# A change to a kernel

A Trainium2 kernel in raw Bass. Each change is traced through the code before it is run; then its result is given, and at the end why.

## The inputs

From the reference program:

~~~python
kernel_name = 'mk_cond_resid_d4_seqx_r4_9c0c0f'
~~~

The reference program's inputs, by name, type and shape:

~~~text
x: float32 [32, 64, 512]
itok_B_1_198: int32 [32]
itok_B_0_3: int32 [32]
itok_B_0_6: int32 [32]
itok_Bx257_0_4111: int32 [32, 257]
itok_B_37_3939: int32 [32]
L0_cond_weights: float32 [200, 64, 64]
L1_cond_W_base: float32 [512, 512]
L1_cond_Wt: float32 [512, 512]
L1_cond_A: float32 [4, 16, 512]
L1_cond_B_w: float32 [4, 512, 16]
L1_cond_Wp: float32 [512, 512]
L1_cond_scaling: float32 [4]
L2_cond_W: float32 [512, 512]
L2_cond_A: float32 [8, 16, 512]
L2_cond_Bm: float32 [8, 512, 16]
L2_cond_scalings: float32 [8]
L3_cond_Wq: float32 [512, 512]
L3_cond_Wk: float32 [256, 512]
L3_cond_Wv: float32 [256, 512]
L3_cond_Wo: float32 [512, 512]
L3_cond_q_norm_scale: float32 [64]
L3_cond_k_norm_scale: float32 [64]
L3_cond_k_blocks: float32 [4112, 4, 16, 64]
L3_cond_v_blocks: float32 [4112, 4, 16, 64]
~~~

## The kernel

This version passes the check below. Parts that the changes do not touch are left out, as marked.

~~~python
from contextlib import ExitStack
import numpy as np
import concourse.bass as bass
from concourse import mybir
F32 = mybir.dt.float32
F32R = mybir.dt.float32r
ARENA = 26880
I32 = mybir.dt.int32
U32 = mybir.dt.uint32
ALU = mybir.AluOpType
ACT = mybir.ActivationFunctionType
AX = mybir.AxisListType
NB, T, D, HD = 32, 64, 512, 64
NPAIR = 16
# ... lines 15 to 19 left out
RS, RP, RT, RW = 4, 4, 4, 4
# ... lines 21 to 43 left out
def _banks():
    front = [(("d12", 0), 4), (("u12",), 3), (("d12", 1), 5), (("d12", 2), 6), (("d12", 3), 7)]
    front += [(("x1", 0, fc), fc) for fc in range(4)] + [(("u1",), 4), (("vt",), 5), (("v12",), 6), (("vu",), 7)]
    for G in range(NG):
        front += [(("z1", G), 4), (("z2", G), 5)]
        if G == 2:
            front += [(("win",), 6)]
        if G == 3:
            front += [(("winT",), 6)]
        front += [(("x3", G, o), o) for o in range(4)]
        if G == 1:
            front += [(("io",), 4), (("spA",), 6), (("spB",), 7), (("bw",), 5)]
        for p in range(4 * G, 4 * G + 4):
            front += [(("kv", p), 4 + p % 4)]
            if p == 5:
                front += [(("kill",), 3)]
# ... lines 60 to 69 stand in the diff
        turned += [("pt", 4 * b), ("pt", 4 * b + 1)]
        if b % 2 == 1 and b + 1 < NB:
            turned += [("qt", b // 2 + 1)]
        turned += [("pt", 4 * b + 2), ("pt", 4 * b + 3)]
    table, times = {}, [0] * 8
# ... lines 75 to 81 stand in the diff
            times[bank] += 1
    return table
SEMS = (
    "x1", "u1", "vt", "d12", "u12", "v12", "vu", "z1", "z2", "x3", "kv", "q", "qt", "io", "bw", "kill", "win", "winT",
# ... lines 86 to 96 stand in the diff
    with ctx:
        S = {name: ctx.enter_context(nc.semaphore("s_" + name)) for name in SEMS}
        def sb(name, shape, dt=F32):
            return ctx.enter_context(nc.sbuf_tensor(name, shape, dt))
        psum = [ctx.enter_context(nc.psum_tensor(f"ps{i}", [128, 512], F32)) for i in range(8)]
        PS = _banks()
        def at_(*key):
            return psum[PS[key][0]]
        def bank(*key):
            return S[f"b{PS[key][0]}"]
        def out_of(*key):
            return S[f"b{PS[key][0]}"], PS[key][1] + 1
# ... lines 109 to 120 left out
        ident = c("ident")
        x3T = sb("x3T", [128, 4, 2048])
# ... lines 123 to 132 left out
        yy = sb("yy", [128, 512])
        t1 = sb("t1", [128, 512])
        t2 = sb("t2", [128, 512])
        ss = sb("ss", [128, 4, 8])
        gg = sb("gg", [128, 4, 2, 32])
        nt = sb("nt", [128, 2, 512])
        nq = sb("nq", [128, 2, 512])
# ... lines 140 to 144 left out
        inw = sb("inw", [128, 16], U32)
        base = nc.sbuf_base
        sb("arena", [128, ARENA])
        def place(name, where, shape, dt=F32):
            n = int(np.prod(shape[1:]))
            assert where + n <= ARENA, name
            return nc.alloc_sbuf_tensor_at(name, shape, dt, offset=base + 4 * where)
        def halves(name, where, shape):
            n = int(np.prod(shape[1:]))
            return place(name + "h", where, shape, F32R), place(name + "l", where + n, shape, F32R)
        d12 = halves("d12", 0, [128, 4, 512])
        x1 = halves("x1", 4096, [128, 4, 512])
        x3 = halves("x3", 8192, [128, 4, 512])
        wkv = halves("wkv", 12288, [128, 4, 512])
        u1 = halves("u1", 16384, [128, 4, 128])
        u12 = halves("u12", 17408, [128, 4, 128])
        v12 = halves("v12", 18432, [128, 512])
        vu = halves("vu", 19456, [128, 128])
        v2 = halves("v2", 19712, [128, 512])
        zs = place("zs", 20736, [128, 512], F32R)
# ... lines 165 to 171 stand in the diff
        Pp = place("Pp", 8192, [128, RP, 448])
        Sp = place("Sp", 9984, [128, RS, 320])
        Fo = place("Fo", 11264, [128, 2, 512])
        PT = place("PT", 12288, [128, RT, 384])
        oTd = halves("oT", 13824, [128, 2, 2, 2, 128])
        qraw = [place("qraw" + n, at, [128, 512]) for n, at in zip("abcd", (7680, 15872, 21632, 22144))]
        ks = place("ks", 16384, [128, 2, 2, 640])
        KVn = place("KVn", 18944, [128, 4, 512])
        mask = place("mask", 20992, [128, 2, 320])
# ... lines 181 to 185 left out
        wkr = slot(0)
        wqr = slot(2)
# ... lines 188 to 197 left out
        E = tmp[0:32, 0:672].rearrange("p (i b) -> p i b", b=32)
# ... lines 199 to 205 left out
        rows = tmp[0:32, 1664:1920]
        win = tmq[0:32, 1344:1664]
        wine = tmq[0:32, 1664:1984]
# ... lines 209 to 227 left out
        PAIRS = range(NPAIR)
        KJ = [("k", p, 8 * (p // 4) + p % 4) for p in PAIRS]
        QJ = [("q", p, 8 * (p // 4) + p % 4 + 4) for p in PAIRS]
        LATE = (12, 13, 14, 15)
        def late_part(b):
            a, part_ = divmod(b - 2, 4)
            return (LATE[a], part_) if 0 <= a < 4 else (None, 0)
# ... lines 235 to 237 left out
        ALL = slice(None)
        def part(t, *ix):
            return tuple(a[ix] for a in t)
# ... lines 241 to 243 left out
        def _(pe):
            mm, tr = nc.tensor.matmul, nc.tensor.transpose
            def empty(*key):
                b, n = PS[key]
                if n:
                    pe.wait_ge(S[f"b{b}"], n)
                return psum[b]
            def three(ps, w, x, start, stop):
                mm(ps, w[1], x[0], start=start, stop=False)
                mm(ps, w[0], x[1], start=False, stop=False)
                return mm(ps, w[0], x[0], start=False, stop=stop)
# ... lines 255 to 280 left out
            def products():
# ... lines 282 to 290 left out
                for i in range(4):
                    C = slice(i * 128, i * 128 + 128)
# ... lines 293 to 295 left out
            def products_low():
                pe.wait_ge(*out_of("vt"))
# ... lines 298 to 305 left out
            def ranks(G):
                ps = empty("z1", G)
                if G == 0:
                    pe.wait_ge(*out_of("u1"))
                for k in range(4):
                    pe.wait_ge(*out_of("x1", G, k))
# ... lines 312 to 314 left out
                if G == 0:
                    pe.wait_ge(*out_of("u12"))
                for k in range(4):
                    three(ps[:, :], part(u12, ALL, k, ALL), part(x1, ALL, k, ALL), k == 0, False)
            def ranks_low(G):
# ... lines 320 to 324 left out
                mm(ps[:, :], vu[0][:, :], zs[:, :], start=False, stop=True).then_inc(S["z2"])
            def dense(G, o, beside=()):
                C = slice(o * 128, o * 128 + 128)
                if G == 0 and o == 0:
                    pe.wait_ge(*out_of("d12", 3))
# ... lines 330 to 334 left out
            def first(G, o):
                C = slice(o * 128, o * 128 + 128)
# ... lines 337 to 339 left out
                mm(ps[:, :], v12[1][:, C], zs[:, :], start=False, stop=False)
                mm(ps[:, :], v12[0][:, C], zs[:, :], start=False, stop=False)
            def second(G, o):
                C = slice(o * 128, o * 128 + 128)
                if o == 0:
                    if G == 0:
                        pe.wait_ge(S["v2c"], 1)
                    pe.wait_ge(S["z2c"], G + 1)
                three(at_("x3", G, o)[:, :], part(v2, ALL, C), part(z2, ALL, ALL), False, True).then_inc(S["x3"])
            def kv(p):
# ... lines 350 to 359 stand in the diff
                ps = empty("q", p)
                for k in range(4):
                    ins = three(ps[:, :], part(x3, ALL, k, C), part(wq, ALL, k, ALL), k == 0, k == 3)
                ins.then_inc(S["q"])
            def qt(p):
                pe.wait_ge(S[f"ql{p % 2}"], 16 * (p // 2 + 1))
                ps = empty("qt", p)
                for gp in range(2):
                    for h in range(2):
                        o = ps[:, gp * 256:(gp + 1) * 256].rearrange("p (b h t) -> p h b t", b=2, h=2)[:, h]
                        ins = tr(o, ql[:, p % 2, h * 256 + gp * 128:h * 256 + gp * 128 + 128], ident)
                ins.then_inc(S["qt"])
            def index_old():
                pe.wait_ge(S["rows"], 1)
# ... lines 374 to 377 left out
            def index_spread():
                pe.wait_ge(S["E"], 1)
# ... lines 380 to 385 left out
                mm(ps[0:32, 8:9], E[:, 20, :], ones[:, 0:1], start=True, stop=True).then_inc(S["bw"])
            def index_kill():
                pe.wait_ge(S["cross"], 1)
# ... lines 389 to 392 left out
                mm(ps[0:32, 16:32], CB[:, 128:160], vB, start=False, stop=True).then_inc(S["kill"])
            def index_win():
                pe.wait_ge(S["alive"], 1)
                ps = empty("win")
                for i in range(21):
                    mm(ps[0:32, i * 16:(i + 1) * 16], MA[:, i * 32:(i + 1) * 32], VA[:, :], start=True, stop=False)
                    ins = mm(ps[0:32, i * 16:(i + 1) * 16], MB[:, i * 32:(i + 1) * 32], VB[:, :], start=False, stop=True)
# ... lines 400 to 402 left out
            def index_winT():
                pe.wait_ge(S["wine"], 1)
                i32 = c("ident", 0, 32)[:, 0:32]
                ps = empty("winT")
                for j in range(2):
# ... lines 408 to 415 stand in the diff
            products_low()
            for G in range(NG):
                ranks(G)
                beside = iter(index_win() if G == 2 else ())
                if G == 3:
# ... lines 421 to 434 left out
                if G == 0:
                    pe.wait_ge(S["wkv"], 1)
# ... lines 437 to 440 left out
                    kv(p)
                    if p == 5:
                        index_kill()
                if G < NG - 1:
                    layer0(G + 1)
# ... lines 446 to 451 stand in the diff
                for c_ in range(2):
                    pe.wait_ge(S[f"patch{p % RO}{h}{c_}"], 16 * (p // RO + 1))
                if h == 0:
                    pe.wait_ge(S[f"new{p % 4}"], 16 * (p // 4 + 1))
                for gp in range(2):
                    ps = empty("kt", b, gp)
                    for c_ in range(2):
                        ins = tr(ps[:, c_ * 128:(c_ + 1) * 128], KVo[:, p % RO, h * 2 + c_, gp * 128:(gp + 1) * 128], ident)
                    if h == 0:
                        ins = tr(ps[:, 256:384], KVn[:, p % 4, gp * 128:(gp + 1) * 128], ident)
                    ins.then_inc(S["kt"])
            def scores(j):
                b, gp = j // 2, j % 2
                p, h = b // 2, b % 2
                if j % 4 == 0:
                    pe.wait_ge(*out_of("qt", p))
                pe.wait_ge(*out_of("kt", b, gp))
                ps = (empty("s", 2 * j), empty("s", 2 * j + 1))
                C = slice(gp * 256 + h * 128, gp * 256 + h * 128 + 128)
                for g2, R in enumerate((slice(0, 64), slice(64, 128))):
                    mm(ps[g2][:, 0:320], qT[R, p % RQ, C], ks[R, p % 2, gp, h * 320:h * 320 + 320], start=True,
                       stop=True).then_inc(S["s"])
            def turn(j):
                a = 64 - 64 * (j // 2 % 2)
                for n in (2 * j, 2 * j + 1):
                    pe.wait_ge(S["norm"], n + 1)
# ... lines 478 to 481 left out
            def values(j):
                b, gp = j // 2, j % 2
                p, h = b // 2, b % 2
                ps = empty("o", b) if gp == 0 else at_("o", b)
                for n in (2 * j, 2 * j + 1):
                    pe.wait_ge(*out_of("pt", n))
                old_v = [KVo[:, p % RO, h * 2 + c_, 256:512] for c_ in range(2)]
                new_v = [KVn[:, p % 4, 256:512]]
                for c_, val in enumerate(new_v + old_v if h else old_v + new_v):
                    for g2 in range(2):
                        g = 2 * gp + g2
                        ins = mm(ps[g2 * 64:g2 * 64 + 64, gp * 128:gp * 128 + 128], val[:, g * 64:g * 64 + 64],
# ... lines 494 to 508 stand in the diff
                for i, j in ((1, 0), (0, 1), (0, 0)):
# ... lines 510 to 521 stand in the diff
                if 0 < b < NB:
                    scores(2 * b + 1)
                if b + 1 < NB:
                    keys(b + 1)
                p, u = pair_out(b)
# ... lines 527 to 534 stand in the diff
                    qt(b // 2 + 1)
                if now:
                    turn(2 * b + 1)
        @block.scalar
        def _(act):
            copy = nc.scalar.copy
            def x1c(G):
                for fc in range(4):
                    act.wait_ge(S["x1"], 4 * G + fc + 1)
                    copy(x1[0][:, fc, :], at_("x1", G, fc)[:, :]).then_inc(S["x1h"])
            def square(kind, p, i):
                w = 256 if kind == "k" else 512
                act.wait_ge(S["kv" if kind == "k" else "q"], p + 1)
                if i >= 2:
                    act.wait_ge(S["ssum"], i - 1)
                nc.scalar.square(sq[:, i % 2, 0:w], at_("kv" if kind == "k" else "q", p)[:, 0:w]).then_inc(S["sq"])
            def aside(p):
                act.wait_ge(S["q"], p + 1)
                copy(qraw[p - LATE[0]][:, :], at_("q", p)[:, :]).then_inc(bank("q", p))
            def root(kind, p, i):
                act.wait_ge(S["ssum"], i + 1)
                r = ss[:, i % 4, 0:4 if kind == "k" else 8]
                nc.scalar.activation(r, r, ACT.Sqrt, bias=c("eps")).then_inc(S["root"])
            def new_v(p):
                act.wait_ge(S["turned"], p + 1)
                if p >= 2:
                    act.wait_ge(S[f"n{p % 2}"], 16 * (p // 2))
                copy(nt[:, p % 2, 256:512], at_("kv", p)[:, 256:512]).then_inc(bank("kv", p))
            for i in range(4):
                act.wait_ge(S["d12"], i + 1)
                copy(d12[0][:, i, :], at_("d12", i)[:, :]).then_inc(S["d12h"])
            act.wait_ge(S["u12"], 1)
            copy(u12[0][:, :, :].rearrange("p a b -> p (a b)"), at_("u12")[:, :]).then_inc(S["u12h"])
            x1c(0)
            act.wait_ge(S["u1"], 1)
            copy(u1[0][:, :, :].rearrange("p a (b n) -> p a b n", b=2), twice("u1")).then_inc(S["u1h"])
            act.wait_ge(S["wkr"], 16)
            for k in range(4):
                copy(wkv[0][:, k, :], wkr[:, k, :]).then_inc(S["wkvh"])
            act.wait_ge(S["wqr"], 16)
            for k in range(4):
                copy(wq[0][:, k, :], wqr[:, k, :]).then_inc(S["wqh"])
            act.wait_ge(S["ang"], 1)
            nc.scalar.activation(sc[:, 0, :], sq[:, 0, :], ACT.Sin)
# ... lines 579 to 591 stand in the diff
                    root(*KJ[p])
                    new_v(p)
                if G == NG - 1:
                    break
                x1c(G + 1)
                square(*QJ[4 * G])
                for p in range(4 * G, 4 * G + 4):
                    root(*QJ[p])
# ... lines 600 to 616 stand in the diff
                act.wait_ge(S["kt"], 2 * b + gp + 1)
                if p >= 2:
                    act.wait_ge(S["s"], 8 * (p - 2) + 6 + 2 * gp)
                first, last = ((0, 384), (384, 640))[h]
                copy(ks[:, p % 2, gp, first:last], at_("kt", b, gp)[:, 0:last - first]).then_inc(bank("kt", b, gp))
            def turned_p(m):
# ... lines 623 to 626 left out
                copy(PT[:, m % RT, :], at_("pt", m)[:, 0:384]).then_inc(bank("pt", m))
            def exponent(n):
                act.wait_ge(*out_of("s", n))
                if n == 0:
                    act.wait_ge(S["pzero"], 1)
                if n >= RP:
                    act.wait_ge(S["pt"], n - RP + 1)
                nc.scalar.activation(Pp[:, n % RP, 64:384], Sp[:, n % RS, :], ACT.Exp, bias=nmx[:, n:n + 1],
                                     scale=-1.0, accum_out=sm[:, n:n + 1]).then_inc(S["exp"])
            def high_o(b):
                act.wait_ge(S["pv"], 2 * b + 2)
                if b >= 4:
                    act.wait_ge(S["f"], b // 2 - 1)
# ... lines 640 to 647 stand in the diff
                if now:
                    exponent(4 * b)
                    exponent(4 * b + 1)
                if past:
                    high_o(b - 1)
                if now:
                    exponent(4 * b + 2)
                    exponent(4 * b + 3)
                if b + 1 < NB:
                    kth(b + 1, 0)
# ... lines 658 to 661 left out
                if u == 1:
# ... lines 663 to 665 left out
                    copy(Fo[:, p % 2, :], at_("f", p)[:, :]).then_inc(bank("f", p))
# ... lines 667 to 671 left out
        def _(dve):
# ... lines 673 to 678 left out
            def step(ins):
                dve.wait_ge(S["vstep"], mark(ins))
# ... lines 681 to 687 left out
            v.memset(nt[:, 0, :], 1.0).then_inc(S["plain"])
            def with_identity(k):
                o1, o2 = (raw[:, k, k * 128:(k + 1) * 128] for raw in (d1r, d2r))
# ... lines 691 to 693 left out
                v.tensor_tensor(o2, o2, ident, ALU.add).then_inc(S["d12i"])
# ... lines 695 to 700 left out
            v.tensor_tensor(w0i[:, :], w0i[:, :], cint("c").to_broadcast([128, 16]), ALU.add).then_inc(S["w0i"])
            v.tensor_tensor(ti[:, 2:3], ti[:, 0:1], cint("b257"), ALU.add).then_inc(S["ti"])
# ... lines 703 to 714 left out
            def blockdiag(G):
# ... lines 716 to 718 left out
                for h in range(2):
                    a = slice(h * 64, h * 64 + 64)
                    idb = c("ident", h * 64, h * 64 + 64)[:, a]
                    ins = v.tensor_tensor(w0[a, G % 2, :, a], stage(G)[a, :, :],
# ... lines 723 to 726 left out
            def x1l(G):
                for fc in range(4):
                    dve.wait_ge(S["x1h"], 4 * G + fc + 1)
                    low_half(x1, (ALL, fc, ALL), at_("x1", G, fc)[:, :]).then_inc(bank("x1", G, fc))
            def lows(high, t, raw):
                for k in range(4):
                    dve.wait_ge(S[high], k + 1)
                    ins = v.tensor_tensor(t[1][:, k, :], raw[:, k, :], t[0][:, k, :], ALU.subtract)
# ... lines 735 to 741 left out
            def angles():
                ang = t1[:, :].rearrange("p (a d) -> p a d", a=16)
# ... lines 744 to 760 left out
                v.tensor_copy(nmx[:, 0:1], dst[:, 0:1]).then_inc(S["ang"])
# ... lines 762 to 774 left out
            v.tensor_copy(v1T[:, :, :].rearrange("p a (b n) -> p a b n", b=2), twice("vt")).then_inc(bank("vt"))
            dve.wait_ge(S["u1h"], 1)
            u = [t[:, :, :].rearrange("p a (b n) -> p a b n", b=2) for t in u1]
            v.tensor_tensor(u[1], twice("u1"), u[0], ALU.subtract).then_inc(bank("u1"))
# ... lines 779 to 782 left out
            v.tensor_tensor(v2[1][:, :], v2r, v2[0][:, :], ALU.subtract).then_inc(S["v2c"])
            def scaled_halves(key, cols, t, sem):
                dve.wait_ge(S[key], 1)
                v.tensor_scalar(t1[:, 0:cols], at_(key)[:, 0:cols], f("s1"), None, ALU.mult).then_inc(bank(key))
                dve.wait_ge(*out_of(key))
                step(v.tensor_copy(t[0][:, :], t1[:, 0:cols]))
                v.tensor_tensor(t[1][:, :], t1[:, 0:cols], t[0][:, :], ALU.subtract).then_inc(S[sem])
                dve.wait_ge(S[sem], 1)
            def cache_rows():
# ... lines 792 to 796 left out
                v.tensor_tensor(E, blkf.unsqueeze(2).to_broadcast([32, 21, 32]),
                                c("ident", 0, 32)[:, 0:32].unsqueeze(1).to_broadcast([32, 21, 32]), ALU.mult).then_inc(S["E"])
# ... lines 799 to 801 left out
                v.tensor_copy(kvf, rf).then_inc(S["rows"])
# ... lines 803 to 809 left out
            def match():
                dve.wait_ge(S["bw"], 1)
                v.tensor_copy(bwA, at_("bw")[:, 0:1])
                v.tensor_copy(bwB, at_("bw")[0:32, 8:9]).then_inc(bank("bw"))
                dve.wait_ge(*out_of("bw"))
                a, b_ = at_("spA"), at_("spB")
                v.tensor_scalar(MA[:, 0:320], a[:, 0:320], bwA, None, ALU.is_equal)
                v.tensor_scalar(MB[:, 0:320], a[0:32, 0:320], bwB, None, ALU.is_equal).then_inc(bank("spA"))
                v.tensor_scalar(MA[:, 320:672], b_[:, 0:352], bwA, None, ALU.is_equal)
                v.tensor_scalar(MB[:, 320:672], b_[0:32, 0:352], bwB, None, ALU.is_equal).then_inc(S["spread"])
                v.scalar_tensor_tensor(CA, b_[:, 192:352], bwA, c("la"), ALU.is_equal, ALU.mult).then_inc(S["spread"])
                v.scalar_tensor_tensor(CB, b_[0:32, 192:352], bwB, c("lb", 0, 32), ALU.is_equal, ALU.mult).then_inc(bank("spB"))
                dve.wait_ge(*out_of("spB"))
                v.tensor_copy(kvf, rf).then_inc(S["cross"])
            def survive():
# ... lines 825 to 827 left out
                v.tensor_scalar(tB, ps[0:32, 16:32], 0.0, None, ALU.is_equal).then_inc(bank("kill"))
                dve.wait_ge(*out_of("kill"))
# ... lines 830 to 832 left out
                v.tensor_tensor(VB[:, :], tB, gB, ALU.mult).then_inc(S["alive"])
            def winners():
# ... lines 835 to 840 left out
                v.scalar_tensor_tensor(wine, win, -1.0, wine, ALU.add, ALU.add).then_inc(S["wine"])
            def indices():
# ... lines 843 to 846 left out
                v.tensor_copy(inw[0:64, :], pr[:, 0, :]).then_inc(S["inw"])
                v.tensor_copy(inw[64:128, :], pr[:, 1, :]).then_inc(bank("winT"))
            def masked_rank(s, G, mk):
                dve.wait_ge(S[s], G + 1)
                v.tensor_tensor(t1[:, :].rearrange("p (b t) -> p b t", b=8),
                                at_(s, G)[:, :].rearrange("p (b t) -> p b t", b=8),
                                mk[:, 8 * G:8 * G + 8].unsqueeze(2).to_broadcast([128, 8, 64]), ALU.mult).then_inc(bank(s, G))
                dve.wait_ge(*out_of(s, G))
            def z1c(G):
                masked_rank("z1", G, mk1)
                step(v.tensor_copy(zs[:, :], t1[:, :]))
                v.tensor_tensor(zs[64:128, :], t1[64:128, :], zs[64:128, :], ALU.subtract).then_inc(S["z1c"])
            def z2c(G):
                masked_rank("z2", G, mk2)
                step(v.tensor_copy(z2[0][:, :], t1[:, :]))
                v.tensor_tensor(z2[1][:, :], t1[:, :], z2[0][:, :], ALU.subtract).then_inc(S["z2c"])
            def scaled(nh, src, r):
                w = nh * 64
                return v.tensor_tensor(yy[:, 0:w].rearrange("p (h d) -> p h d", d=64), src[:, 0:w].rearrange("p (h d) -> p h d", d=64),
                                       r.unsqueeze(2).to_broadcast([128, nh, 64]), ALU.mult)
            def reduce(kind, p, i):
                nh = 4 if kind == "k" else 8
                dve.wait_ge(S["sq"], i + 1)
                v.tensor_reduce(ss[:, i % 4, 0:nh], sq[:, i % 2, 0:64 * nh].rearrange("p (h d) -> p h d", d=64), AX.X,
                                ALU.add).then_inc(S["ssum"])
            def scale(kind, p, i):
                nh = 4 if kind == "k" else 8
# ... lines 874 to 897 stand in the diff
                                yy[:, :].rearrange("p (h a d) -> p h a d", a=2, d=32),
                                tr_[:, i % RW, 0, :, :].unsqueeze(1).to_broadcast([128, 8, 2, 32]), ALU.mult).then_inc(S["straight"])
            def add_q(p):
                dve.wait_ge(S["straight"], p + 1)
                dve.wait_ge(S["crossed"], p + 1)
                if p >= 2:
                    dve.wait_ge(S[f"nq{p % 2}"], 16 * (p // 2))
                v.tensor_tensor(nq[:, p % 2, :], t1[:, :], t2[:, :], ALU.add).then_inc(S["qr"])
            def key_job(kind, p, i):
                tb = tr_[:, i % RW, :, :, :]
# ... lines 908 to 910 left out
                dve.wait_ge(S["tr"], i + 1)
# ... lines 912 to 915 left out
                v.tensor_tensor(t2v[:, :, 1, :], y[:, :, 0, :], tb[:, 1, 1, :].unsqueeze(1).to_broadcast([128, 4, 32]),
                                ALU.mult).then_inc(S["turned"])
                dve.wait_ge(S["turned"], p + 1)
                mark(v.tensor_tensor(yy[:, 0:256], t1[:, 0:256], t2[:, 0:256], ALU.add))
                r = ss[:, i % 4, 0:4]
                dve.wait_ge(S["root"], i + 1)
                step(v.reciprocal(r, r))
                if p >= 2:
                    dve.wait_ge(S[f"n{p % 2}"], 16 * (p // 2))
                v.tensor_tensor(nt[:, p % 2, 0:256].rearrange("p (h d) -> p h d", d=64),
                                yy[:, 0:256].rearrange("p (h d) -> p h d", d=64),
# ... lines 927 to 934 stand in the diff
            blockdiag(1)
            z2c(0)
            lows("wkvh", wkv, wkr).then_inc(S["wkv"])
            lows("wqh", wq, wqr).then_inc(S["wqc"])
            for G in range(NG):
# ... lines 940 to 943 left out
                if G == 2:
                    dve.wait_ge(S["win"], 1)
                    v.tensor_copy(w336, at_("win")[0:32, 0:336]).then_inc(bank("win"))
                    dve.wait_ge(*out_of("win"))
# ... lines 948 to 951 left out
                if G == 1:
                    dve.wait_ge(S["io"], 1)
                    v.tensor_copy(io[:, :, :].rearrange("p a b -> p (a b)"), at_("io")[:, 0:64]).then_inc(bank("io"))
# ... lines 955 to 967 left out
                for p in range(4 * G, 4 * G + 4):
                    if p % 4 == 3:
                        dve.wait_ge(S["qr"], p)
                        z1c(G + 1)
                    scale(*QJ[p])
                    rotate_q(*QJ[p])
                    if p % 4 < 3:
                        reduce(*QJ[p + 1])
                    add_q(p)
                dve.wait_ge(S["qr"], 4 * G + 4)
                z2c(G + 1)
            masked = {}
            def maskb(b):
                at = 64 * (b % 2)
# ... lines 982 to 995 stand in the diff
                if j % 2 == 0:
                    dve.wait_ge(S["vstep"], masked[j // 2])
                for n in (2 * j, 2 * j + 1):
                    dve.wait_ge(S["s"], n + 1)
                    if n >= RS:
                        dve.wait_ge(S["exp"], n - RS + 1)
                    v.tensor_tensor_reduce(Sp[:, n % RS, :], at_("s", n)[:, 0:320], mask[:, j // 2 % 2, :],
                                           -0.0625, 3.0e38, ALU.add, ALU.min, nmx[:, n:n + 1]).then_inc(bank("s", n))
            def turned_odd(j):
# ... lines 1005 to 1008 left out
                v.tensor_copy(PT[:, m % RT, :], at_("pt", m)[:, 0:384]).then_inc(bank("pt", m))
            def low_o(b):
                dve.wait_ge(S["oth"], b + 1)
                v.tensor_tensor(oTd[1][:, b // 2 % 2, :, :, b % 2 * 64:b % 2 * 64 + 64],
                                at_("o", b)[:, 0:256].rearrange("p (g h t) -> p g h t", g=2, h=2),
                                oTd[0][:, b // 2 % 2, :, :, b % 2 * 64:b % 2 * 64 + 64], ALU.subtract).then_inc(bank("o", b))
            def over_sum(n):
                dve.wait_ge(S["exp"], n + 1)
                x, r = Pp[:, n % RP, 64:384], sm[:, n:n + 1]
                step(v.reciprocal(r, r))
# ... lines 1019 to 1025 stand in the diff
                    masked_scores(2 * b + 1)
                if past:
                    low_o(b - 1)
                if now:
                    over_sum(4 * b + 2)
# ... lines 1031 to 1044 stand in the diff
            off = bass.IndirectOffsetOnAxis
            def low_x3(G, o):
                pool.wait_ge(*out_of("x3", G, o))
                g.tensor_tensor(x3[1][:, o, :], x3T[:, o, G * 512:(G + 1) * 512], x3[0][:, o, :], ALU.subtract).then_inc(S["x3l"])
            def crossed(kind, p, i):
                y = yy[:, :].rearrange("p (h a d) -> p h a d", a=2, d=32)
                o = t2[:, :].rearrange("p (h a d) -> p h a d", a=2, d=32)
                tb = tr_[:, i % RW, 1, :, :]
                pool.wait_ge(S["tr"], i + 1)
                pool.wait_ge(*out_of("q", p))
                g.tensor_tensor(o[:, :, 0, :], y[:, :, 1, :], tb[:, 0, :].unsqueeze(1).to_broadcast([128, 8, 32]), ALU.mult)
                g.tensor_tensor(o[:, :, 1, :], y[:, :, 0, :], tb[:, 1, :].unsqueeze(1).to_broadcast([128, 8, 32]),
                                ALU.mult).then_inc(S["crossed"])
            def turns(kind, p, i):
                if kind == "q":
                    pool.wait_ge(S["turned"], p + 1)
                elif p >= 4:
                    pool.wait_ge(S["straight"], p - 3)
                    pool.wait_ge(S["crossed"], p - 3)
                for a in range(2):
                    ins = g.tensor_tensor(tr_[:, i % RW, a, :, :], sc[:, 1 - a, 32 * p:32 * p + 32].unsqueeze(1).to_broadcast([128, 2, 32]),
                                          gg[:, (0 if kind == "q" else 2) + a, :, :], ALU.mult)
                ins.then_inc(S["tr"])
# ... lines 1068 to 1095 left out
            for G in range(NG):
# ... lines 1097 to 1108 left out
                if G == 1:
                    pool.wait_ge(*out_of("io"))
                    pool.wait_ge(S["wkv"], 1)
# ... lines 1112 to 1122 left out
            g.tensor_copy(mask[:, 1, 0:64], c("band")[:, 256:320]).then_inc(S["mask0"])
            pool.wait_ge(*out_of("winT"))
            pool.wait_ge(S["n0"], 16 * 8)
            pool.wait_ge(S["n1"], 16 * 8)
            for p in PAIRS:
# ... lines 1128 to 1133 left out
                g.indirect_dma_start(KVn[:, p % 4, :], None, SCR[:, :],
                                     off(ap=inw[:, p:p + 1], axis=0)).then_inc(S[f"new{p % 4}"], 16)
# ... lines 1136 to 1144 left out
                if p == 0:
# ... lines 1146 to 1149 left out
                    ins.then_inc(S["pzero"])
        @block.sync
        def _(sp):
            d = nc.sync.dma_start
            d(d1r[:, 0, :], WB[:, 0, :]).then_inc(S["wb0"], 16)
            d(d2r[:, 0, :], W2[:, 0, :]).then_inc(S["w20"], 16)
            d(ident, CFD[:, 0:128]).then_inc(S["id"], 16)
# ... lines 1157 to 1169 left out
            sp.wait_ge(S["vt"], 1)
            d(wkr, WQKV[:, :, 512:1024]).then_inc(S["wkr"], 16)
            sp.wait_ge(S["vu"], 1)
            d(wqr, WQKV[:, :, 0:512]).then_inc(S["wqr"], 16)
            for G in range(NG):
                if G + 1 < NG:
                    sp.wait_ge(S["x1"], 4 * G + 4)
# ... lines 1177 to 1183 stand in the diff
                for p in range(4 * G, 4 * G + 4):
                    sp.wait_ge(S["kr"], p + 1)
                    sp.wait_ge(*out_of("kv", p))
                    d(SCR[p * 128:(p + 1) * 128, :], nt[:, p % 2, :]).then_inc(S[f"n{p % 2}"], 16)
                for p in range(4 * G, min(4 * G + 4, LATE[0])):
                    sp.wait_ge(S["qr"], p + 1)
                    d(SCRQ[p * 128:(p + 1) * 128, :], nq[:, p % 2, :]).then_inc(S[f"nq{p % 2}"], 16)
            def load_q(p):
                if p >= 2:
# ... lines 1193 to 1200 stand in the diff
                sp.wait_ge(*out_of("f", p))
                d(out[p * 128:(p + 1) * 128, :], Fo[:, p % 2, :]).then_inc(S[f"out{p % 2}"], 16)
                if p in (1, 3, 5, 7):
                    late = LATE[p // 2]
                    sp.wait_ge(S["qr"], late + 1)
                    d(SCRQ[late * 128:(late + 1) * 128, :], nq[:, late % 2, :]).then_inc(S[f"nq{late % 2}"], 16)
                if p + 6 < NPAIR:
                    load_q(p + 6)
            sp.wait_ge(S["out0"], 16 * 8)
            sp.wait_ge(S["out1"], 16 * 8)
def _constants():
# ... lines 1212 to 1228 left out
    half = np.float32(10000.0) ** (np.arange(32, dtype=np.float32) / np.float32(32))
# ... lines 1230 to 1240 left out
def _layout(i):
# ... lines 1242 to 1263 left out
    def rows(w):
# ... lines 1265 to 1270 left out
    wo = a["L3_cond_Wo"].T.reshape(2, 2, 2, 64, 512).transpose(0, 2, 1, 3, 4).reshape(512, 512)
# ... lines 1272 to 1310 left out
~~~

## The check

Each version is built for the chip and then run in the instruction-level simulator with its race detector on. The run must end, and the outputs must be finite and agree with the reference within bounds. A version can fail by a data race, a semaphore race, a deadlock, NaN or inf, wrong values, a read of memory that it has not written, or a refusal by the build. The simulator fills memory that was never written with NaN and refuses most reads of bytes that still belong to an earlier tile.

## Change 1, to the kernel above

~~~diff
--- before.py
+++ after.py
@@ -60,10 +60,11 @@
         if G < NG - 1:
             front += [(("x1", G + 1, fc), fc) for fc in range(4)]
         front += [(("q", p), p % 4 + (4 if G < NG - 1 else 0)) for p in range(4 * G, 4 * G + 4)]
-    score = [("s", n) for n in range(128)]
+    score = [("s", n) for n in range(128) if n not in (2, 3)]
     turned = [("qt", 0), ("kt", 0, 0), ("kt", 0, 1)]
     outs = [("o", b) for b in range(NB)]
-    wide = [("f", p) for p in range(NPAIR)]
+    wide = [("f", p) for p in range(NPAIR - 1)]
+    front += [(("s", 2), 3), (("s", 3), 2)]
     for b in range(NB):
         if b + 1 < NB:
             turned += [("kt", b + 1, 0), ("kt", b + 1, 1)]
@@ -75,7 +76,7 @@
     for key, bank in front:
         table[key] = (bank, times[bank])
         times[bank] += 1
-    for banks, uses in (((0, 1), score), ((4, 5, 6, 7), turned), ((2,), outs), ((3,), wide)):
+    for banks, uses in (((0, 1), score + [("f", NPAIR - 1)]), ((4, 5, 6, 7), turned), ((2,), outs), ((3,), wide)):
         for i, key in enumerate(uses):
             bank = banks[i % len(banks)]
             table[key] = (bank, times[bank])
@@ -86,11 +87,11 @@
     "kt", "s", "pt", "pv", "f",
     "x1h", "u1h", "d12h", "u12h", "wkvh", "wqh", "sincos", "sq", "root", "woh", "exp", "oth",
     "plain", "vstep", "w0i", "ti", "ones", "w0", "d12i", "v12c", "vuc", "wkv", "wqc", "wo", "v2c", "z1c", "z2c",
-    "E", "rows", "cross", "alive", "spread", "wine", "inw", "ang", "ssum", "turned", "straight", "kr", "qr", "norm",
-    "tr", "x3l", "crossed", "pzero", "mask0",
+    "E", "rows", "cross", "alive", "spread", "wine", "inw", "ang", "ssum", "turned", "straight", "scaled", "kr", "qr", "norm",
+    "tr", "x3h", "x3l", "crossed", "pzero", "mask0",
     "b0", "b1", "b2", "b3", "b4", "b5", "b6", "b7",
     "ci", "cf", "id", "fs", "x", "stage0", "stage1", "stage2", "stage3", "blk", "wt", "at", "wp", "bt", "u2r", "v2r",
-    "wb0", "wb1", "wb2", "wb3", "w20", "w21", "w22", "w23", "wqr", "wkr", "wor", "n0", "n1", "nq0", "nq1", "ql0", "ql1", "out0", "out1", "new0", "new1", "new2", "new3",
+    "wb0", "wb1", "wb2", "wb3", "w20", "w21", "w22", "w23", "wqr", "wkr", "wor0", "wor1", "n0", "n1", "nq0", "nq1", "ql0", "ql1", "out0", "out1", "new0", "new1", "new2", "new3",
 ) + tuple(f"{k}{s}{h}{c}" for k in ("old", "patch") for s in range(RO) for h in range(2) for c in range(2))
 def program(nc, X, W0, WB, WT, AT, BT, WP, W2, A2, V2D, WQKV, WO, KV, TBL, CFD, CID, FSD, SCR, SCRQ, out):
     ctx = ExitStack()
@@ -165,7 +166,7 @@
         z2 = halves("z2", 21248, [128, 512])
         v1T = place("v1T", 22272, [128, 4, 128])
         wq = halves("wq", 22784, [128, 4, 512])
-        wor = place("wor", 0, [128, 2, 512])
+        wor = [place("wora", 0, [128, 2, 512]), place("worb", 6656, [128, 2, 512])]
         wo = halves("wo", 1024, [128, 4, 512])
         ql = place("ql", 5120, [128, 2, 512])
         qT = place("qT", 6144, [128, RQ, 512])
@@ -350,10 +351,17 @@
                 G = p // 4
                 C = slice((p % 4) * 128, (p % 4) * 128 + 128)
                 ps = empty("kv", p)
-                for k in range(4):
-                    if p % 4 == 0:
+                if p % 4 == 0:
+                    for k in range(4):
+                        pe.wait_ge(S["x3h"], 4 * G + k + 1)
+                        mm(ps[:, :], x3[0][:, k, C], wkv[1][:, k, :], start=(k == 0), stop=False)
+                        mm(ps[:, :], x3[0][:, k, C], wkv[0][:, k, :], start=False, stop=False)
+                    for k in range(4):
                         pe.wait_ge(S["x3l"], 4 * G + k + 1)
-                    ins = three(ps[:, :], part(x3, ALL, k, C), part(wkv, ALL, k, ALL), k == 0, k == 3)
+                        ins = mm(ps[:, :], x3[1][:, k, C], wkv[0][:, k, :], start=False, stop=(k == 3))
+                else:
+                    for k in range(4):
+                        ins = three(ps[:, :], part(x3, ALL, k, C), part(wkv, ALL, k, ALL), k == 0, k == 3)
                 ins.then_inc(S["kv"])
             def q(p):
                 C = slice((p % 4) * 128, (p % 4) * 128 + 128)
@@ -408,8 +416,8 @@
                     tr(ps[:, j * 32:(j + 1) * 32], wine[:, j * 128:(j + 1) * 128], i32)
                 tr(ps[0:64, 64:96], wine[:, 256:320], i32).then_inc(S["winT"])
             pe.wait_ge(S["plain"], 1)
-            for _ in range(3):
-                mm(psum[0][:, :], nt[:, 0, 0:128], nt[:, 0, :], start=True, stop=True)
+            for w in (512, 512, 256):
+                mm(psum[0][:, 0:w], nt[:, 0, 0:128], nt[:, 0, 0:w], start=True, stop=True)
             products()
             layer0(0)
             factors()
@@ -446,6 +454,8 @@
                 if G == 0:
                     pe.wait_ge(S["wqc"], 1)
                 for p in range(4 * G, 4 * G + 4):
+                    if p == NPAIR - 1:
+                        qt(0)
                     q(p)
             def keys(b):
                 p, h = b // 2, b % 2
@@ -494,15 +504,18 @@
                                  PT[:, (2 * j + g2) % RT, c_ * 128:(c_ + 1) * 128], start=(c_ == 0), stop=(c_ == 2),
                                  skip_group_check=True)
                 ins.then_inc(S["pv"])
+            def residual(p):
+                ps = empty("f", p)
+                for j in range(4):
+                    mm(ps[:, j * 128:(j + 1) * 128], x3T[:, j, p * 128:(p + 1) * 128], ident, is_transpose=True,
+                       start=(j == 0), stop=False, skip_group_check=True)
             def final(p, k):
                 ps = at_("f", p)
                 if k == 0:
                     if p == 0:
                         pe.wait_ge(S["wo"], 2)
-                    empty("f", p)
-                    for j in range(4):
-                        mm(ps[:, j * 128:(j + 1) * 128], x3T[:, j, p * 128:(p + 1) * 128], ident, is_transpose=True,
-                           start=(j == 0), stop=False, skip_group_check=True)
+                    else:
+                        residual(p)
                     pe.wait_ge(*out_of("o", 2 * p + 1))
                 w = part(oTd, ALL, p % 2, k // 2, k % 2, ALL)
                 x = part(wo, ALL, k, ALL)
@@ -510,12 +523,13 @@
                     ins = mm(ps[:, :], w[i], x[j], start=False, stop=(k == 3 and i == j), skip_group_check=True)
                 if k == 3:
                     ins.then_inc(S["f"])
-            qt(0)
             keys(0)
             for b in range(NCYCLE):
                 now, past = b < NB, 1 <= b <= NB
                 if now:
                     scores(2 * b)
+                if b == 0:
+                    scores(1)
                 if past:
                     values(2 * b - 2)
                     values(2 * b - 1)
@@ -527,8 +541,8 @@
                 if p is not None:
                     final(p, 2 * u)
                     final(p, 2 * u + 1)
-                if b == 0:
-                    scores(1)
+                if b == 1:
+                    residual(0)
                 if now:
                     turn(2 * b)
                 if b % 2 == 1 and b + 1 < NB:
@@ -579,13 +593,13 @@
             nc.scalar.activation(sc[:, 1, :], yy[:, :], ACT.Sin).then_inc(S["sincos"])
             act.wait_ge(S["sincos"], 1)
             def split_wo(i):
-                act.wait_ge(S["wor"], 16 * (i + 1))
-                copy(wo[0][:, 2 * i, :], wor[:, 0, :])
-                copy(wo[0][:, 2 * i + 1, :], wor[:, 1, :]).then_inc(S["woh"])
+                act.wait_ge(S[f"wor{i}"], 16)
+                copy(wo[0][:, 2 * i, :], wor[i][:, 0, :])
+                copy(wo[0][:, 2 * i + 1, :], wor[i][:, 1, :]).then_inc(S["woh"])
             for G in range(NG):
                 for o in range(4):
                     act.wait_ge(S["x3"], 4 * G + o + 1)
-                    copy(x3[0][:, o, :], at_("x3", G, o)[:, :])
+                    copy(x3[0][:, o, :], at_("x3", G, o)[:, :]).then_inc(S["x3h"])
                     copy(x3T[:, o, G * 512:(G + 1) * 512], at_("x3", G, o)[:, :]).then_inc(bank("x3", G, o))
                 for p in range(4 * G, 4 * G + 4):
                     square(*KJ[p])
@@ -600,17 +614,19 @@
                     if p % 4 < 3:
                         square(*QJ[p + 1])
             split_wo(0)
+            split_wo(1)
             for p in LATE[0:3]:
                 square(*QJ[p])
                 aside(p)
                 root(*QJ[p])
-                if p == LATE[0]:
-                    split_wo(1)
             square(*QJ[LATE[3]])
+            aside(LATE[3])
             def qtc(p):
                 act.wait_ge(S["qt"], p + 1)
                 if p >= RQ:
                     act.wait_ge(S["s"], 8 * (p - RQ) + 8)
+                if p == 1:
+                    act.wait_ge(S["wo"], 2)
                 copy(qT[:, p % RQ, :], at_("qt", p)[:, :]).then_inc(bank("qt", p))
             def kth(b, gp):
                 p, h = b // 2, b % 2
@@ -640,8 +656,6 @@
                 copy(oTd[0][:, b // 2 % 2, :, :, b % 2 * 64:b % 2 * 64 + 64],
                      at_("o", b)[:, 0:256].rearrange("p (g h t) -> p g h t", g=2, h=2)).then_inc(S["oth"])
             kth(0, 0)
-            kth(0, 1)
-            aside(LATE[3])
             root(*QJ[LATE[3]])
             for b in range(NCYCLE):
                 now, past = b < NB, 1 <= b <= NB
@@ -874,24 +888,39 @@
                 r = ss[:, i % 4, 0:nh]
                 dve.wait_ge(S["root"], i + 1)
                 step(v.reciprocal(r, r))
-                if p in LATE:
-                    step(scaled(8, qraw[p - LATE[0]], r))
-                else:
-                    scaled(8, at_("q", p), r).then_inc(bank("q", p))
-                    dve.wait_ge(*out_of("q", p))
-            def rotate_alone(p, i, part_):
+                scaled(8, at_("q", p), r).then_inc(bank("q", p))
+                dve.wait_ge(*out_of("q", p))
+            def late_q(p, i, piece, half):
+                C, H = slice(half * 256, half * 256 + 256), slice(half * 4, half * 4 + 4)
                 y, o1, o2 = (t[:, :].rearrange("p (h a d) -> p h a d", a=2, d=32) for t in (yy, t1, t2))
                 tb = tr_[:, i % RW, :, :, :]
-                if part_ == 0:
+                r = ss[:, i % 4, :]
+                if piece == 0:
+                    if half == 0:
+                        dve.wait_ge(S["root"], i + 1)
+                        step(v.reciprocal(r, r))
+                    v.tensor_tensor(yy[:, C].rearrange("p (h d) -> p h d", d=64),
+                                    qraw[p - LATE[0]][:, C].rearrange("p (h d) -> p h d", d=64),
+                                    r[:, H].unsqueeze(2).to_broadcast([128, 4, 64]), ALU.mult).then_inc(S["scaled"])
+                if piece == 1:
+                    dve.wait_ge(S["scaled"], 2 * (p - LATE[0]) + 2)
                     dve.wait_ge(S["tr"], i + 1)
-                    v.tensor_tensor(o1, y, tb[:, 0, :, :].unsqueeze(1).to_broadcast([128, 8, 2, 32]), ALU.mult).then_inc(S["straight"])
-                if part_ == 1:
-                    for a in range(2):
-                        ins = v.tensor_tensor(o2[:, :, a, :], y[:, :, 1 - a, :],
-                                              tb[:, 1, a, :].unsqueeze(1).to_broadcast([128, 8, 32]), ALU.mult)
-                    ins.then_inc(S["crossed"])
-                if part_ == 2:
-                    add_q(p)
+                    ins = v.tensor_tensor(o1[:, H, :, :], y[:, H, :, :],
+                                          tb[:, 0, :, :].unsqueeze(1).to_broadcast([128, 4, 2, 32]), ALU.mult)
+                    if half:
+                        ins.then_inc(S["straight"])
+                if piece == 2:
+                    ins = v.tensor_tensor(o2[:, :, half, :], y[:, :, 1 - half, :],
+                                          tb[:, 1, half, :].unsqueeze(1).to_broadcast([128, 8, 32]), ALU.mult)
+                    if half:
+                        ins.then_inc(S["crossed"])
+                if piece == 3:
+                    dve.wait_ge(S["straight"], p + 1)
+                    dve.wait_ge(S["crossed"], p + 1)
+                    dve.wait_ge(S[f"nq{p % 2}"], 16 * (p // 2))
+                    ins = v.tensor_tensor(nq[:, p % 2, C], t1[:, C], t2[:, C], ALU.add)
+                    if half:
+                        ins.then_inc(S["qr"])
             def rotate_q(kind, p, i):
                 dve.wait_ge(S["tr"], i + 1)
                 v.tensor_tensor(t1[:, :].rearrange("p (h a d) -> p h a d", a=2, d=32),
@@ -927,8 +956,8 @@
                                 r.unsqueeze(2).to_broadcast([128, 4, 64]), ALU.mult).then_inc(S["kr"])
             def lows_wo(i):
                 dve.wait_ge(S["woh"], i + 1)
-                v.tensor_tensor(wo[1][:, 2 * i, :], wor[:, 0, :], wo[0][:, 2 * i, :], ALU.subtract)
-                v.tensor_tensor(wo[1][:, 2 * i + 1, :], wor[:, 1, :], wo[0][:, 2 * i + 1, :], ALU.subtract).then_inc(S["wo"])
+                v.tensor_tensor(wo[1][:, 2 * i, :], wor[i][:, 0, :], wo[0][:, 2 * i, :], ALU.subtract)
+                v.tensor_tensor(wo[1][:, 2 * i + 1, :], wor[i][:, 1, :], wo[0][:, 2 * i + 1, :], ALU.subtract).then_inc(S["wo"])
             scaled_halves("v12", 512, v12, "v12c")
             scaled_halves("vu", 128, vu, "vuc")
             z1c(0)
@@ -982,14 +1011,16 @@
                 masked[b] = mark(v.scalar_tensor_tensor(mask[:, b % 2, at:at + 256], c("iotac"), thr[:, b:b + 1],
                                                         c("band")[:, 0:256], ALU.add, ALU.min))
             lows_wo(0)
+            lows_wo(1)
             reduce(*QJ[LATE[0]])
-            lows_wo(1)
             reduce(*QJ[LATE[1]])
             maskb(0)
             reduce(*QJ[LATE[2]])
             dve.wait_ge(S["qt"], 1)
             v.tensor_copy(qT[:, 0, :], at_("qt", 0)[:, :]).then_inc(bank("qt", 0))
             reduce(*QJ[LATE[3]])
+            dve.wait_ge(S["kt"], 2)
+            v.tensor_copy(ks[:, 0, 1, 0:384], at_("kt", 0, 1)[:, 0:384]).then_inc(bank("kt", 0, 1))
             def masked_scores(j):
                 if j == 0:
                     dve.wait_ge(S["mask0"], 1)
@@ -1019,7 +1050,13 @@
                 v.tensor_scalar(x, x, r, None, ALU.mult).then_inc(S["norm"])
             for b in range(NB + 1):
                 now, past = b < NB, b >= 1
-                if now:
+                job, piece = late_part(b)
+                if b == 0:
+                    masked_scores(0)
+                    masked_scores(1)
+                    over_sum(0)
+                    over_sum(1)
+                elif now:
                     masked_scores(2 * b)
                     over_sum(4 * b)
                     over_sum(4 * b + 1)
@@ -1031,14 +1068,13 @@
                     over_sum(4 * b + 3)
                 if b + 1 < NB:
                     maskb(b + 1)
+                if job:
+                    late_q(job, QJ[job][2], piece, 0)
                 if now:
                     turned_odd(2 * b)
                     turned_odd(2 * b + 1)
-                job, piece = late_part(b)
-                if job and piece == 0:
-                    scale(*QJ[job])
-                if job and piece >= 1:
-                    rotate_alone(job, QJ[job][2], piece - 1)
+                if job:
+                    late_q(job, QJ[job][2], piece, 1)
         @block.gpsimd
         def _(pool):
             g = nc.gpsimd
@@ -1177,7 +1213,8 @@
                     d(xs, X[:, G + 1, :, :]).then_inc(S["x"], 16)
                 if G == 3:
                     sp.wait_ge(S["x3"], 16)
-                    d(wor[:, :, :], WO[:, 0:2, :]).then_inc(S["wor"], 16)
+                    d(wor[0][:, :, :], WO[:, 0:2, :]).then_inc(S["wor0"], 16)
+                    d(wor[1][:, :, :], WO[:, 2:4, :]).then_inc(S["wor1"], 16)
                     for p in range(2):
                         sp.wait_ge(S[f"nq{p}"], 16)
                         d(ql[:, p, :], SCRQ[p * 128:(p + 1) * 128, :]).then_inc(S[f"ql{p}"], 16)
@@ -1193,8 +1230,6 @@
                     sp.wait_ge(S["qt"], p - 1)
                 sp.wait_ge(S[f"nq{p % 2}"], 16 * (p // 2 + 1))
                 d(ql[:, p % 2, :], SCRQ[p * 128:(p + 1) * 128, :]).then_inc(S[f"ql{p % 2}"], 16)
-            sp.wait_ge(S["wo"], 1)
-            d(wor[:, :, :], WO[:, 2:4, :]).then_inc(S["wor"], 16)
             for p in range(2, 6):
                 load_q(p)
             for p in PAIRS:
~~~

### Trace

1. Hunks, in order.
 - `_banks`: s2 and s3 leave banks 0/1 for banks 3 and 2; f15 leaves bank 3 for the 0/1 list.
 - `SEMS`: adds `scaled`, `x3h`, `wor0`, `wor1`; drops `wor`.
 - `wor`: becomes two buffers, at 0 and 6656.
 - `kv`: for p%4==0 the high terms go first, on `x3h`.
 - Warm-up matmuls become narrower.
 - `qt(0)` moves before `q(15)`.
 - `residual` is split out of `final`; `residual(0)` goes at b==1.
 - `scores(1)` goes before `keys(1)`.
 - ACT: `split_wo` reads per-buffer semaphores, both splits run first, `aside(15)` is earlier, `qtc(1)` waits on `wo`, and `kth(0,1)` is removed.
 - DVE: `late_q` replaces `rotate_alone`, `lows_wo` indexes buffers, a `ks` copy is added, and the b==0 order changes.
 - SP: both `wor` loads go under G==3.

2. Bank table. For G=3, q12..q15 take banks 0..3. The appended entries put s2 in bank 3 after q15 and s3 in bank 2 after q14. `o` then follows s3 in bank 2 and f0 follows s2 in bank 3. The score list has 126 entries: s0 in bank 0, s1 in bank 1, s4 at index 2 in bank 0, s126 at index 124 in bank 0, s127 in bank 1. f15 at index 126 takes bank 0. Each s pair still uses two different banks, so the two row tiles (`slice(0, 64)`, `slice(64, 128)`) never share one, as the PSUM page of the Trainium skill requires.

3. Who releases them? q14 and q15 are released by `aside`, after `square` on the same queue. s2 and s3 are released by `masked_scores(1)`, which waits `s` at 3 and 4. PE entered those banks through `empty`, so the increments of b2 and b3 by ACT and then DVE are chained. f15 follows s126's release.

4. Could the start of the attention phase deadlock? PE runs q12, q13, q14, qt(0), q15, keys(0), scores(0), scores(1), keys(1), turn(0). qt(0) needs `ql0` at 16, which SP issues after `x3` 16 and `nq0` 16, and bank 4 released by new_v(12). None of these needs q15.
 ACT: both splits need only SP's loads. square(15), i=31, waits `ssum` 30, which reduce 29 supplies. root(14) waits 31, which reduce 30 supplies; that reduce stands before DVE's wait on `qt`. Then come aside(15), kth(0,0) on `kt` 1, and root(15) on `ssum` 32.
 DVE: lows_wo(0) and (1), reduces 28, 29, maskb(0), reduce 30, `qt` 1, reduce 31, `kt` 2. Reduce 31 precedes the `kt` wait, so root(15) is served. keys(0) needs the Pool gathers, which need `n0`/`n1` 128, and all `kr` increments precede this. Pool's lines 1136-1144 are left out; the printed ones show no wait on later DVE work. No cycle appears.

5. Who writes `ks[:, 0, 1, 0:384]` now that kth(0,1) is gone? DVE does, after `kt` 2, with `.then_inc(bank("kt", 0, 1))`. scores(1) waits `out_of("kt", 0, 1)`, the same single increment of b6. The width matches `(0, 384)` for h=0. ACT rewrites this slot at p=2 after `s` reaches 8, which PE reaches only past that wait. Both operands are fp32, PSUM to SBUF, legal for VectorE.

6. DVE at b=0 runs masked_scores(0), masked_scores(1), over_sum(0), over_sum(1). Is masked_scores(1) run twice? Line 1026 continues the old `if now:` block, now `elif now:`, so it is skipped at b=0. ACT's exponents 0 and 1 need s0 and s1, then 2 and 3 need s2 and s3, all supplied. turn(0) gets `norm` 2.

7. Memory of `worb`: 6656 + 1024 = 7680, ending where qraw a starts. It lies in x1's low half (6144..8192). SP waits `x3` 16 first, after the last x1 read by PE. qT slot 0 is 6144..6656, untouched. Slot 1 starts at 6656; its first writer is qtc(1), which waits `wo` 2, after DVE's last read of `worb`. Slots above 1 follow on ACT's queue. `wora` at 0..1024 lies in d12, dead by then. The high halves are written by `split_wo` after `wor0` or `wor1` reaches 16, one DMA per semaphore. Anything placed there by left-out lines cannot be checked.

8. `kv` for p%4==0: the terms are x3h·wkvl, x3h·wkvh and x3l·wkvh for each k, the same set as `three`. Start falls once at k=0 and stop on the last. `x3h` gets one increment per copy, 16 in all; the wait 4G+k+1 runs 1..4 at G=0 and 13..16 at G=3. Later p follow the `x3l` waits on PE. Does an early read of x3h expose an overwrite? ACT rewrites x3h for G+1 only after `x3`, issued by PE behind these reads and completing in program order.

9. `residual(0)` at b==1 waits b3 past s2. PE then leaves bank 3 alone until final(0,0), whose `start=False` matmuls add. The PSUM page says an fp32 transpose does set the has_written bits, and no first_mm touches bank 3 in between. final(0) cannot precede it: it needs o(1), whose values(2), values(3) are issued at b=2. For p≥1 `final` calls `residual(p)`. x3T is complete: `x3l` 16 is behind `out_of("x3", ...)` of every o.

10. `late_q`, job 12: b=2..5 as pieces 0..3; job 15: b=14..17. Piece 0: the reciprocal is stepped, two halves of yy are written, each incrementing `scaled`, reaching 2 for p=12 and 8 for p=15. Piece 1 waits 2(p-12)+2, so exactly those. H selects 4 heads, shape [128,4,2,32], and `tb[:, 0]` broadcasts to match. Piece 2: output part `half` comes from `1 - half`, the old loop over a. Piece 3 waits `straight` and `crossed` p+1, both incremented at half 1 only. `nq0` 96 for p=12 counts six stores; p=14 needs 112, from SP at f1, sent well before b=13; p=15 needs late 13, sent after f3, before b=17. Only half 1 increments `qr`, behind half 0 in VectorE's strict FIFO.
 Is yy or t1 rewritten while still read? Piece 3's waits cover yy's readers, and the next job's stepped reciprocal comes after the t1 reads.

11. Remaining. The warm-up reads `nt[:, 0, 0:w]`, filled by the memset behind `plain`. `scale` loses its LATE branch and is called only for p below 12. Three net semaphores are added; the printed names come to 119 plus 8·RO, and RO is left out.

12. Weighing: no fault follows from the printed lines. The riskiest new access is the load into `worb` over x1 and future qT slots; `sp.wait_ge(S["x3"], 16)` closes one side and qtc(1)'s `act.wait_ge(S["wo"], 2)` the other. The next is DVE's `ks` copy, closed by `out_of("kt", b, gp)`. The forecast is a pass, with some doubt left for hidden placements and Pool's waits.

Verdict before the run: it passes the check (chance of passing: 86 in 100).

### Result

The version passed the check. It also gave the right result on a Trainium2 chip.

## Why change 1 passed

A near version failed with a data race:

~~~text
RaceCondition: Single-core race (core 0)
READ(x3h_53) without proper synchronization with prior op WRITE(x3h_53) which is Activation instruction #21, but this READ is only synchronized with Activation instructions through #14.
Prior Instruction I-3449 : ACT TensorCopy wait:S[s_x3]>=1 out=[dt.float32r@x3h_53_set:[[2048, 128], [1, 512]]] in=[dt.float32@ps0_set:[[512, 128], [1, 512]]] 
Current Instruction I-320 :  PE Matmult wait:S[s_b4]>=3 out=[dt.float32@ps4_set:[[512, 128], [1, 512]]] in=[dt.float32r@wkvl_56_set:[[2048, 128], [1, 512]], dt.float32r@x3h_53_set:[[2048, 128], [1, 128]]] start_tensor_calc=True stop_tensor_calc=False tile_size=(128, 128) tile_position=(0, 0) 
~~~

From that version to this one:

~~~diff
--- before.py
+++ after.py
@@ -89,5 +89,5 @@
     "plain", "vstep", "w0i", "ti", "ones", "w0", "d12i", "v12c", "vuc", "wkv", "wqc", "wo", "v2c", "z1c", "z2c",
     "E", "rows", "cross", "alive", "spread", "wine", "inw", "ang", "ssum", "turned", "straight", "scaled", "kr", "qr", "norm",
-    "tr", "x3l", "crossed", "pzero", "mask0",
+    "tr", "x3h", "x3l", "crossed", "pzero", "mask0",
     "b0", "b1", "b2", "b3", "b4", "b5", "b6", "b7",
     "ci", "cf", "id", "fs", "x", "stage0", "stage1", "stage2", "stage3", "blk", "wt", "at", "wp", "bt", "u2r", "v2r",
@@ -354,4 +354,5 @@
                 if p % 4 == 0:
                     for k in range(4):
+                        pe.wait_ge(S["x3h"], 4 * G + k + 1)
                         mm(ps[:, :], x3[0][:, k, C], wkv[1][:, k, :], start=(k == 0), stop=False)
                         mm(ps[:, :], x3[0][:, k, C], wkv[0][:, k, :], start=False, stop=False)
@@ -599,5 +600,5 @@
                 for o in range(4):
                     act.wait_ge(S["x3"], 4 * G + o + 1)
-                    copy(x3[0][:, o, :], at_("x3", G, o)[:, :])
+                    copy(x3[0][:, o, :], at_("x3", G, o)[:, :]).then_inc(S["x3h"])
                     copy(x3T[:, o, G * 512:(G + 1) * 512], at_("x3", G, o)[:, :]).then_inc(bank("x3", G, o))
                 for p in range(4 * G, 4 * G + 4):
~~~

The change lets PE start `kv(0)` before Pool has made the low halves. In the kernel before the change every such matmul stood behind `pe.wait_ge(S["x3l"], 4 * G + k + 1)`. Pool's `low_x3` increments `x3l` after waiting on `out_of("x3", G, o)`, so that wait also covered ACT's copy into `x3[0]`.

The reordered high terms run before any `x3l` wait. They are safe because the copy now carries `.then_inc(S["x3h"])` and PE waits on `x3h` for 4 * G + k + 1: 1 to 4 at G=0 and 13 to 16 at G=3.

The near version has neither. Its message names I-3449, the ACT write of `x3h_53` waiting `s_x3` >= 1, and I-320, the PE matmul into ps4 waiting only `s_b4` >= 3. Three is the bank's count before `kv(0)`: d12 0, u1, z1 0.

The printed ACT copies and activations count 4, 1, 4, 1 and 4 to reach #14, the last `wkv` high copy. Four `wq` copies and two Sin follow, so #21 is the first x3 high copy. PE was thus ordered only with the `wkv` split.

The rule comes from the message, and the architecture page agrees: engines are ordered only through semaphores.

The trace in hindsight. The forecast was right. Step 8 decided it: it matched the 16 `x3h` increments with PE's waits and closed the later overwrite. It did not say that the old `x3l` wait had carried this order, and step 12 ranked `worb` and the `ks` copy as riskier. One phrase is too broad: step 1 says that the warm-up matmuls become narrower, but only the last of the three does, from 512 to 256 columns; nothing rests on it. The pass settles, for the simulator, the doubts about hidden placements and Pool's waits left in steps 4, 7 and 12. Step 11's claim that `scale` runs only for p below 12 leans on left-out lines, as does step 7's count of qT slots. The right result on the chip is a reported run; the near version on a chip is not run.

To carry over. When matmuls are reordered ahead of a wait, list every producer that the wait covered through another engine, and check that each operand now read earlier is still covered by a wait with the right count, as here by the wait on the increment of the copy that writes `x3[0]`.
